# A change to a kernel

A Trainium2 kernel in Tile for eight cores. Each change is traced through the code before it is run; then its result is given, and at the end why.

## The inputs

From the reference program:

~~~python
kernel_name = 'mk_decoder_preln_d1_seqx_r2_166523'
~~~

The reference program's inputs, by name, type and shape, before any split over the cores:

~~~text
x: bfloat16 [16, 256, 1024]
ctx_2048: bfloat16 [16, 256, 1024]
L0_attn_w_q: bfloat16 [1024, 1024]
L0_attn_w_k: bfloat16 [1024, 1024]
L0_attn_w_v: bfloat16 [1024, 1024]
L0_attn_w_o: bfloat16 [1024, 1024]
L0_ffn_A: bfloat16 [8, 64, 1024]
L0_ffn_B: bfloat16 [8, 1024, 64]
L0_ffn_Wr: bfloat16 [8, 1024]
L0_ffn_br: bfloat16 [8]
~~~

## The kernel

This version passes the check below.

~~~python
import numpy as np
import ml_dtypes
from concourse import mybir
from concourse.masks import make_identity
from concourse.libnrt import PhysicalAddress, get_dma_mask_from_physical, logical_to_physical_core_id
F32 = mybir.dt.float32
BF = mybir.dt.bfloat16
U32 = mybir.dt.uint32
AF = mybir.ActivationFunctionType
ALU = mybir.AluOpType
AX = mybir.AxisListType
R8 = ("core_a", "core_b", "hbm")
GROUPS = [list(range(8))]
def input_shard_spec():
    return {
        "x": (R8, None, None),
        "ctx_2048": (R8, None, None),
        "L0_attn_w_q": (R8, None),
        "L0_attn_w_k": (R8, None),
        "L0_attn_w_v": (R8, None),
        "L0_attn_w_o": (R8, None),
        "L0_ffn_A": (None, None, R8),
        "L0_ffn_B": (None, R8, None),
    }
def _rope_tables():
    p = np.arange(128)
    inv = 1.0 / 10000.0 ** ((p % 32).astype(np.float64) / 32)
    ang = inv[:, None] * np.arange(256)[None, :]
    c = np.cos(ang)
    s = np.sin(ang) * np.where(p % 64 < 32, 1.0, -1.0)[:, None]
    return np.concatenate([c, c, s, s, np.eye(128)[p ^ 32]], axis=1).astype(ml_dtypes.bfloat16)
def _phys(logical, node):
    return logical_to_physical_core_id(logical, node, trn_type="TRN2")
def mix(*lists):
    items = []
    for li, l in enumerate(lists):
        for i, f in enumerate(l):
            items.append(((i + 0.5) / len(l), li, f))
    items.sort(key=lambda z: z[:2])
    return [f for _, _, f in items]
def merge(*lists):
    for f in mix(*lists):
        f()
def kernel(tc, ins, outs):
    nc = tc.nc
    V, S, G, T = nc.vector, nc.scalar, nc.gpsimd, nc.tensor
    x, ctx = ins["x"], ins["ctx_2048"]
    out = outs[0]
    xf = x.rearrange("b s d -> (b s) d")
    cf = ctx.rearrange("b s d -> (b s) d")
    from contextlib import ExitStack
    with ExitStack() as es:
        cst = es.enter_context(tc.sbuf_pool(name="cst", bufs=1))
        big = es.enter_context(tc.sbuf_pool(name="big", bufs=1))
        wev = es.enter_context(tc.sbuf_pool(name="wev", bufs=4))
        wk = es.enter_context(tc.sbuf_pool(name="wk", bufs=2))
        ps = es.enter_context(tc.psum_pool(name="ps", bufs=1))
        def p_mm():
            return ps.tile([128, 512], F32, name="mm", tag="mm", bufs=2)
        def p_tr(shape=(128, 8, 128), dt=BF):
            return ps.tile(list(shape), dt, name="tr", tag="tp", bufs=2)
        def p_att():
            return ps.tile([128, 2, 512], F32, name="att", tag="att", bufs=2)
        def p_pv():
            return ps.tile([128, 2, 2, 65], F32, name="pv", tag="tp", bufs=2)
        x_sb = big.tile([128, 4, 1024], BF, name="x_sb")
        x1 = big.tile([128, 4, 1024], F32, name="x1")
        ctxT = big.tile([128, 8, 512], BF, name="ctxT")
        qk = big.tile([128, 2, 8, 512], BF, name="qk", tag="qk", bufs=1)
        qT, kT = qk[:, 0], qk[:, 1]
        vaug = big.tile([128, 4, 16, 66], BF, name="vaug")
        caug = big.tile([128, 4, 16, 66], BF, name="caug")
        ident = cst.tile([128, 128], BF, name="ident")
        mask = cst.tile([128, 256], F32, name="mask")
        sel = cst.tile([128, 8, 128], BF, name="sel")
        rope = cst.tile([128, 1152], BF, name="rope")
        rcos, rsin, rperm = rope[:, 0:512], rope[:, 512:1024], rope[:, 1024:1152]
        iota8 = cst.tile([128, 8], F32, name="iota8")
        wr_nat = cst.tile([8, 1024], BF, name="wr_nat")
        wrT = cst.tile([128, 8, 8], BF, name="wrT")
        br_sb = cst.tile([1, 8], BF, name="br_sb")
        spread8 = cst.tile([8, 512], BF, name="spread8")
        ones1 = cst.tile([1, 128], BF, name="ones1")
        junk = cst.tile([128, 8, 256], BF, name="junk")
        jn = [0]
        sp = tc.sbuf_pool(name="start", bufs=1)
        st = sp.__enter__()
        Sync = mybir.DependencyInfo(mybir.DependencyClass.Sync, mybir.DependencyReason.DATA)
        wnames = ["L0_attn_w_v", "L0_attn_w_q", "L0_attn_w_k", "L0_attn_w_o"]
        wld = [st.tile([128, 1024], BF, name=f"wld{i}") for i in range(4)]
        def ldw(i, h=2):
            c = slice(0, 1024) if h == 2 else slice(h * 512, h * 512 + 512)
            return nc.sync.dma_start(out=wld[i][:, c], in_=ins[wnames[i]][:, c])
        def ldx(t):
            return nc.sync.dma_start(out=x_sb[:, t], in_=xf[t * 128:(t + 1) * 128, :])
        ldw(0, 0)
        ldw(0, 1)
        ldx(0)
        ldw(1)
        ldx(1)
        ldw(2)
        rope_d = nc.inline_tensor(_rope_tables(), name="rope_tab")
        nc.sync.dma_start(out=rope[:], in_=rope_d[:, :])
        cn = st.tile([128, 4, 1024], BF, name="cn")
        a_ld = st.tile([128, 4, 128], BF, name="a_ld")
        b_ld = st.tile([128, 8, 64], BF, name="b_ld")
        is0 = nc.sync.snap(nc.sync.partition_id() == 0)
        S.preload_act_table_set("natural_log_exp_and_others")
        epst = cst.tile([128, 1], F32, name="epst")
        V.memset(epst[:], 1e-5)
        make_identity(nc, ident[:])
        mx = [cst.tile([128, 2, 128], BF, name=f"mx{b}") for b in range(2)]
        def consts():
            G.memset(vaug[:, :, :, 64:65], 1.0)
            G.memset(mask[:], 0.0)
            G.affine_select(mask[:, 128:256], mask[:, 128:256], pattern=[[-1, 128]], compare_op=ALU.is_ge, fill=-1e30, base=0, channel_multiplier=1)
            for m in mx:
                G.memset(m[:], 0.0)
            G.memset(sel[:], 0.0)
            G.affine_select(sel[:], sel[:], pattern=[[-1, 8], [0, 128]], compare_op=ALU.not_equal, fill=-1.0, base=0, channel_multiplier=1)
            G.affine_select(sel[:], sel[:], pattern=[[-1, 8], [0, 128]], compare_op=ALU.not_equal, fill=-1.0, base=-64, channel_multiplier=1)
            G.memset(caug[:, :, :, 64:65], 1.0)
            G.iota(iota8[:], pattern=[[1, 8]], base=0, channel_multiplier=0, allow_small_or_imprecise_dtypes=True)
            G.memset(ones1[:], 1.0)
            G.memset(spread8[:], 1.0)
            G.affine_select(spread8[:], spread8[:], pattern=[[1, 512]], compare_op=ALU.is_ge, fill=0.0, base=0, channel_multiplier=-64)
            G.affine_select(spread8[:], spread8[:], pattern=[[-1, 512]], compare_op=ALU.is_ge, fill=0.0, base=63, channel_multiplier=64)
        def layernorm(src, dst, act=False):
            stat = wk.tile([128, 2, 6], F32, name="bst", tag="bst", bufs=4)
            mv = wk.tile([128, 2], F32, name="mv", tag="mv", bufs=4)
            rstd = wk.tile([128, 1], F32, name="rstd", tag="rstd", bufs=4)
            for h in range(2):
                V.bn_stats(stat[:, h], src[:, h * 512:(h + 1) * 512])
            V.bn_aggr(mv[:], stat[:].rearrange("p a b -> p (a b)"))
            S.activation(rstd[:], mv[:, 1:2], AF.Ln, bias=epst[:])
            S.activation(rstd[:], rstd[:], AF.Exp, scale=-0.5)
            if act:
                nb = wk.tile([128, 1], F32, name="nb", tag="nb", bufs=4)
                V.tensor_scalar(nb[:], mv[:, 0:1], rstd[:], -1.0, ALU.mult, ALU.mult)
                S.activation(dst, src, AF.Identity, bias=nb[:], scale=rstd[:])
            else:
                V.tensor_scalar(dst, src, mv[:, 0:1], rstd[:], ALU.subtract, ALU.mult)
        def layernorm_sums(src, sums, dst):
            nm = wk.tile([128, 1], F32, name="nm", tag="nm", bufs=4)
            sq = wk.tile([128, 1], F32, name="sq", tag="sq", bufs=4)
            rstd = wk.tile([128, 1], F32, name="rstd", tag="rstd", bufs=4)
            jk = wk.tile([128, 1024], BF, name="jk", tag="jk", bufs=1)
            V.tensor_scalar(nm[:], sums[:, 0:1], sums[:, 1:2], -1.0 / 1024, ALU.add, ALU.mult)
            S.activation(jk[:], src, AF.Square, bias=nm[:], accum_out=sq[:])
            S.activation(rstd[:], sq[:], AF.Ln, bias=epst[:], scale=1.0 / 1024)
            S.activation(rstd[:], rstd[:], AF.Exp, scale=-0.5)
            nb = wk.tile([128, 1], F32, name="nb", tag="nb", bufs=4)
            V.tensor_mul(nb[:], nm[:], rstd[:])
            V.tensor_scalar(dst[:, 0:512], src[:, 0:512], nm[:], rstd[:], ALU.add, ALU.mult)
            S.activation(dst[:, 512:1024], src[:, 512:1024], AF.Identity, bias=nb[:], scale=rstd[:])
        def transpose_split(src, dstT, t):
            for h, evac in ((0, V.tensor_copy), (1, S.copy)):
                pt = p_tr((128, 4, 128))
                for k in range(4):
                    T.transpose(pt[:, k], src[:, (4 * h + k) * 128:(4 * h + k + 1) * 128], ident[:])
                evac(dstT[:, 4 * h:4 * h + 4, t * 128:(t + 1) * 128], pt[:])
        def transpose_tok(src, dstT, t, evac):
            pt = p_tr()
            for k in range(8):
                T.transpose(pt[:, k], src[:, k * 128:(k + 1) * 128], ident[:])
            evac(dstT[:, :, t * 128:(t + 1) * 128], pt[:])
        U16 = mybir.dt.uint16
        def dequant(i, h=2):
            g0, g1 = (0, 8) if h == 2 else (4 * h, 4 * h + 4)
            n = g1 - g0
            w = wld[i][:, g0 * 128:g1 * 128]
            sm = st.tile([128, n], F32, name="sm", tag="sm", bufs=2)
            scl = st.tile([128, n], F32, name="scl", tag="scl", bufs=2)
            aw = st.tile([128, n * 128], BF, name="aw", tag="aw", bufs=2)
            sg = st.tile([128, n * 128], U16, name="sg", tag="sg", bufs=2)
            if i == 0:
                S.activation(aw[:], w, AF.Abs, scale=2.0)
                V.tensor_reduce(sm[:], w.rearrange("p (g k) -> p g k", g=n), AX.X, ALU.add, apply_absolute_value=True)
                V.tensor_scalar(scl[:], sm[:], 1.0 / 128, 1e-8, ALU.mult, ALU.max)
            else:
                for g in range(n):
                    c = slice(g * 128, (g + 1) * 128)
                    S.activation(aw[:, c], w[:, c], AF.Abs, scale=2.0, accum_out=sm[:, g:g + 1])
                V.tensor_scalar(scl[:], sm[:], 1.0 / 256, 1e-8, ALU.mult, ALU.max)
            V.tensor_single_scalar(sg[:], w.bitcast(U16), 0x8000, ALU.bitwise_and)
            for q in range(n // 4):
                for g in range(4 * q, 4 * q + 4):
                    c = slice(g * 128, (g + 1) * 128)
                    V.tensor_scalar(w[:, c], aw[:, c], scl[:, g:g + 1], scl[:, g:g + 1], ALU.is_gt, ALU.mult)
                c = slice(q * 512, (q + 1) * 512)
                V.tensor_tensor(sg[:, c], sg[:, c], w[:, c].bitcast(U16), ALU.bitwise_or)
            pt = p_tr((128, n, 128))
            for k in range(n):
                T.transpose(pt[:, k], sg[:, k * 128:(k + 1) * 128].bitcast(BF), ident[:])
            return pt
        wg = [wev.tile([128, 8, 1024], BF, name=f"wg{i}", tag="wev") for i in range(4)]
        wv = wg[0][:].rearrange("p r c -> p (r c)").rearrange("p (h r c) -> p h r c", h=2, r=8)
        xnT1 = big.tile([128, 8, 512], BF, name="xnT", tag="xnT", bufs=2)
        def ln1(t):
            xn = wk.tile([128, 1024], BF, name="xn", tag="xn")
            layernorm(x_sb[:, t], xn[:])
            return lambda: transpose_tok(xn, xnT1, t, S.copy)
        def gather(dst, src, sem):
            inc = cc.remote_dma_broadcast_einops(dst, src, remote_sem=sem, repeat="R p f -> S p R f")
            cc.wait_inc(sem, inc, acquire=[dst])
        class Deq:
            def __init__(self, i, g0, g1):
                self.i, self.g0, self.n = i, g0, g1 - g0
                n = self.n
                self.w = wld[i][:, g0 * 128:g1 * 128]
                self.sm = st.tile([128, n], F32, name="sm", tag="sm", bufs=2)
                self.scl = st.tile([128, n], F32, name="scl", tag="scl", bufs=2)
                self.aw = st.tile([128, n * 128], BF, name="aw", tag="aw", bufs=2)
                self.sg = st.tile([128, n * 128], U16, name="sg", tag="sg", bufs=2)
            def absum(self, a, b):
                for g in range(a, b):
                    c = slice(g * 128, (g + 1) * 128)
                    S.activation(self.aw[:, c], self.w[:, c], AF.Abs, scale=2.0, accum_out=self.sm[:, g:g + 1])
            def absonly(self):
                S.activation(self.aw[:], self.w, AF.Abs, scale=2.0)
            def red(self):
                V.tensor_reduce(self.sm[:], self.w.rearrange("p (g k) -> p g k", g=self.n), AX.X, ALU.add, apply_absolute_value=True)
            def sign(self):
                V.tensor_single_scalar(self.sg[:], self.w.bitcast(U16), 0x8000, ALU.bitwise_and)
            def scale(self, f):
                V.tensor_scalar(self.scl[:], self.sm[:], f / 128, 1e-8, ALU.mult, ALU.max)
            def quant(self, a, b):
                for g in range(a, b):
                    c = slice(g * 128, (g + 1) * 128)
                    V.tensor_scalar(self.w[:, c], self.aw[:, c], self.scl[:, g:g + 1], self.scl[:, g:g + 1], ALU.is_gt, ALU.mult)
            def join(self, a, b):
                c = slice(a * 128, b * 128)
                V.tensor_tensor(self.sg[:, c], self.sg[:, c], self.w[:, c].bitcast(U16), ALU.bitwise_or)
            def trans(self):
                self.pt = p_tr((128, self.n, 128))
                for k in range(self.n):
                    T.transpose(self.pt[:, k], self.sg[:, k * 128:(k + 1) * 128].bitcast(BF), ident[:])
            def send(self, dst, ws, sem):
                S.copy(ws, self.pt[:].rearrange("p a b -> p (a b)"))
                gather(dst, ws, sem)
        class Ln1:
            def __init__(self, t):
                self.t = t
                self.stat = wk.tile([128, 2, 6], F32, name="bst", tag="bst", bufs=4)
                self.mv = wk.tile([128, 2], F32, name="mv", tag="mv", bufs=4)
                self.rstd = wk.tile([128, 1], F32, name="rstd", tag="rstd", bufs=4)
                self.xn = wk.tile([128, 1024], BF, name="xn", tag="xn")
            def stats(self):
                for h in range(2):
                    V.bn_stats(self.stat[:, h], x_sb[:, self.t, h * 512:(h + 1) * 512])
                V.bn_aggr(self.mv[:], self.stat[:].rearrange("p a b -> p (a b)"))
            def rs(self):
                S.activation(self.rstd[:], self.mv[:, 1:2], AF.Ln, bias=epst[:])
                S.activation(self.rstd[:], self.rstd[:], AF.Exp, scale=-0.5)
            def apply(self):
                V.tensor_scalar(self.xn[:], x_sb[:, self.t], self.mv[:, 0:1], self.rstd[:], ALU.subtract, ALU.mult)
            def trans(self):
                transpose_tok(self.xn, xnT1, self.t, S.copy)
        def v_half(t, pm, h, n):
            for k in range(4):
                T.matmul(pm[:], xnT1[:, 4 * h + k, t * 128:(t + 1) * 128], wv[:, h, 4 * n:4 * n + 4, k * 128:(k + 1) * 128], start=h + k == 0, stop=h + k == 4)
        def v_evac(t, pm, n):
            S.copy(vaug[:, t, 8 * n:8 * n + 8, 0:64], pm[:].rearrange("p (h d) -> p h d", d=64))
        EN = mybir.EngineType
        with tc.collective(replica_groups=GROUPS, shared_outs=[w[:] for w in wg[:3]], sems=4) as cc, tc.manual_schedule(engines={EN.DVE, EN.Activation, EN.PE}):
            d0, d1, dq, dk = Deq(0, 0, 4), Deq(0, 4, 8), Deq(1, 0, 8), None
            l0, l1 = Ln1(0), Ln1(1)
            wsv = [st.tile([128, 512], BF, name=f"wsv{h}") for h in range(2)]
            d0.absonly()
            d0.red()
            d0.sign()
            d0.scale(1)
            d1.absonly()
            d1.red()
            d0.quant(0, 4)
            d0.join(0, 4)
            d0.trans()
            d1.sign()
            d1.scale(1)
            dq.absum(0, 3)
            d0.send(wv[:, 0], wsv[0][:], cc.sems[0])
            d1.quant(0, 4)
            d1.join(0, 4)
            d1.trans()
            l0.stats()
            dq.absum(3, 7)
            d1.send(wv[:, 1], wsv[1][:], cc.sems[1])
            trg0 = cc.last_trigger
            dq.absum(7, 8)
            dq.sign()
            dq.scale(0.5)
            l0.rs()
            dq.quant(0, 2)
            l0.apply()
            dk = Deq(2, 0, 8)
            dk.absum(0, 6)
            l0.trans()
            dq.quant(2, 8)
            dq.join(0, 8)
            dk.absum(6, 8)
            dq.trans()
            dq.send(wg[1][:], wld[1][:], cc.sems[2])
            l1.stats()
            l1.rs()
            dk.sign()
            dk.scale(0.5)
            dk.quant(0, 4)
            l1.apply()
            dk.quant(4, 8)
            dk.join(0, 8)
            pv0 = [p_mm(), p_mm()]
            v_half(0, pv0[0], 0, 0)
            v_half(0, pv0[1], 0, 1)
            l1.trans()
            v_half(0, pv0[0], 1, 0)
            dk.trans()
            v_half(0, pv0[1], 1, 1)
            v_evac(0, pv0[0], 0)
            dk.send(wg[2][:], wld[2][:], cc.sems[3])
            v_evac(0, pv0[1], 1)
            trg = cc.last_trigger
        with tc.issue_after(trg0.ins):
            consts()
        _, wq, wkk, wo = wg
        late = ldx(2)
        tc.add_manual_dep(late.ins, trg.ins.name, Sync, reason="weights first")
        with tc.issue_after(late.ins):
            ldx(3)
            ldw(3)
            nc.sync.dma_start(out=cn[:], in_=cf.rearrange("(t p) d -> p t d", p=128))
            nc.sync.dma_start(out=a_ld[:], in_=ins["L0_ffn_A"].rearrange("e r i -> (e r) i").rearrange("(j p) i -> p j i", p=128))
            nc.sync.dma_start(out=b_ld[:], in_=ins["L0_ffn_B"].rearrange("e o r -> o e r"))
            nc.sync.dma_start(out=wr_nat[:], in_=ins["L0_ffn_Wr"][:, :])
            nc.sync.dma_start(out=br_sb[:], in_=ins["L0_ffn_br"][None, :])
        def wo_gather():
            nonlocal_cc = tc.collective(replica_groups=GROUPS, shared_outs=[wg[3][:]], sems=1)
            pt = dequant(3)
            S.copy(wld[3][:], pt[:].rearrange("p a b -> p (a b)"))
            with nonlocal_cc as c2, tc.high_priority():
                inc = c2.remote_dma_broadcast_einops(wg[3][:], wld[3][:], remote_sem=c2.sems[0], repeat="R p f -> S p R f")
                c2.wait_inc(c2.sems[0], inc, acquire=[wg[3][:]])
        def ctx_T(t):
            def f():
                transpose_tok(cn[:, t], ctxT, t, S.copy)
                G.tensor_copy(caug[:, t, :, 0:64], cn[:, t].rearrange("p (h d) -> p h d", d=64))
            return f
        ab = cst.tile([128, 1024], BF, name="ab")
        def ab_T():
            pt = p_tr()
            for j in range(4):
                T.transpose(pt[:, j], a_ld[:, j], ident[:])
                T.transpose(pt[:, 4 + j], b_ld[:].rearrange("p e r -> p (e r)")[:, j * 128:(j + 1) * 128], ident[:])
            S.copy(ab[:], pt[:].rearrange("p a b -> p (a b)"))
            pt = p_tr((128, 8, 8))
            for k in range(8):
                T.transpose(pt[:, k], wr_nat[:, k * 128:(k + 1) * 128], ident[0:8, 0:8])
            S.copy(wrT[:], pt[:])
        def v_list(t):
            l = []
            for n in range(2):
                def f(n=n):
                    pm = p_mm()
                    for k in range(8):
                        T.matmul(pm[:], xnT1[:, k, t * 128:(t + 1) * 128], wv[:, k // 4, 4 * n:4 * n + 4, (k % 4) * 128:(k % 4 + 1) * 128], start=k == 0, stop=k == 7)
                    S.copy(vaug[:, t, 8 * n:8 * n + 8, 0:64], pm[:].rearrange("p (h d) -> p h d", d=64))
                l.append(f)
            return l
        def qk_list(w, dstT, b):
            bc = slice(b * 256, b * 256 + 256)
            l = []
            for j in range(4):
                box = {}
                def f(j=j, box=box):
                    pm = p_mm()
                    for uu in range(2):
                        for k in range(8):
                            T.matmul(pm[:, uu * 256:uu * 256 + 256], w[:, 2 * j + uu, k * 128:(k + 1) * 128], xnT1[:, k, bc], start=k == 0, stop=k == 7)
                    t1 = wk.tile([128, 512], BF, name="t1", tag="t1", bufs=2)
                    S.copy(t1[:], pm[:])
                    t3 = wk.tile([128, 512], BF, name="t3", tag="t3", bufs=2)
                    t4 = wk.tile([128, 512], BF, name="t4", tag="t4", bufs=2)
                    V.tensor_mul(t4[:], t1[:], rsin)
                    G.tensor_mul(t3[:], t1[:], rcos)
                    box.update(t3=t3, t4=t4)
                def g(j=j, box=box):
                    pm = p_mm()
                    T.matmul(pm[:], rperm, box["t4"][:], start=True, stop=True)
                    V.tensor_add(dstT[:, 2 * j:2 * j + 2, bc], box["t3"][:].rearrange("p (a b) -> p a b", a=2), pm[:].rearrange("p (a b) -> p a b", a=2))
                l += [f, g]
            return [l[0], l[2], l[1], l[4], l[3], l[6], l[5], l[7]]
        class Att:
            def __init__(self, qt, kt, va, b):
                self.qt, self.kt, self.va, self.b = qt, kt, va, b
                self.pT, self.mT = {}, {}
            def s(self, p, us):
                def f():
                    q0 = self.b * 256
                    w = 128 + 128 * p
                    sp_ = p_att()
                    for i, u in enumerate(us):
                        for hh in range(2):
                            r = slice(64 * hh, 64 * hh + 64)
                            T.matmul(sp_[:, hh, i * w:(i + 1) * w], self.qt[r, u, q0 + 128 * p:q0 + 128 * p + 128], self.kt[r, u, q0:q0 + w], start=True, stop=True)
                    for i, u in enumerate(us):
                        for hh in range(2):
                            jn[0] += 1
                            V.tensor_tensor_reduce(junk[:, jn[0] % 8, 0:w], sp_[:, hh, i * w:(i + 1) * w], mask[:, 256 - w:256], scale=1.0, scalar=-3e38, op0=ALU.add, op1=ALU.max, accum_out=mx[self.b][:, p, u + 64 * hh:u + 64 * hh + 1])
                return f
            def start(self):
                self.y = lt.tile([128, 2, 1024], BF, name="y", tag="y")
            def m(self, parts=(0, 1)):
                def f():
                    pt = p_tr((128, 2, 128))
                    mT = lt.tile([128, 256], BF, name="mT", tag="mT", bufs=3)
                    for p in parts:
                        T.transpose(pt[:, p], mx[self.b][:, p], ident[:])
                        self.mT[p] = mT
                    V.tensor_copy(mT[:, parts[0] * 128:parts[-1] * 128 + 128], pt[:, parts[0]:parts[-1] + 1].rearrange("p a b -> p (a b)"))
                return f
            def a(self, u, parts=(0, 1)):
                def f():
                    sp_ = p_att()
                    q0 = self.b * 256
                    n = 128 * (len(parts) + (1 in parts))
                    blocks = {(0, 1): [(0, 0, 256, 0), (1, 128, 128, 256)], (0,): [(0, 0, 128, 0)], (1,): [(0, 128, 128, 0), (1, 128, 128, 128)]}[parts]
                    for i, (kk, qf, w, c) in enumerate(blocks):
                        last = i == len(blocks) - 1
                        for hh in range(2):
                            r = slice(64 * hh, 64 * hh + 64)
                            T.matmul(sp_[:, hh, c:c + w], self.kt[r, u, q0 + kk * 128:q0 + kk * 128 + 128], self.qt[r, u, q0 + qf:q0 + qf + w], start=i == 0, stop=False)
                        for hh in range(2):
                            r = slice(64 * hh, 64 * hh + 64)
                            T.matmul(sp_[:, hh, c:c + w], sel[r, u], self.mT[parts[0]][r, qf:qf + w], start=False, stop=last)
                    pT = lt.tile([128, 2, 384], BF, name="pT", tag="pT", bufs=7)
                    S.activation(pT[:, :, 0:n], sp_[:, :, 0:n], AF.Exp, scale=0.125)
                    if parts == (0, 1):
                        dg = pT[:].rearrange("p h (c q) -> p h c q", c=3)[:, :, 0::2, :]
                        G.affine_select(dg, dg, pattern=[[0, 2], [0, 2], [1, 128]], compare_op=ALU.is_ge, fill=0.0, base=0, channel_multiplier=-1)
                    else:
                        dg = pT[:, :, n - 128:n]
                        G.affine_select(dg, dg, pattern=[[0, 2], [1, 128]], compare_op=ALU.is_ge, fill=0.0, base=0, channel_multiplier=-1)
                    self.pT[u] = pT
                return f
            def bb(self, u, parts=(0, 1)):
                def f():
                    pT, va, b, y = self.pT[u], self.va, self.b, self.y
                    pv = p_pv()
                    o = 0 if parts == (1,) else 128
                    for hh in range(2):
                        h = 2 * u + hh
                        if 0 in parts:
                            T.matmul(pv[:, 0, hh], pT[:, hh, 0:128], va[:, 2 * b, h, 0:65], start=True, stop=True)
                        if 1 in parts:
                            T.matmul(pv[:, 1, hh], pT[:, hh, o:o + 128], va[:, 2 * b, h, 0:65], start=True, stop=False)
                            T.matmul(pv[:, 1, hh], pT[:, hh, o + 128:o + 256], va[:, 2 * b + 1, h, 0:65], start=False, stop=True)
                    rc = lt.tile([128, 2, 2], F32, name="rc", tag="rc", bufs=8)
                    pr = slice(parts[0], parts[-1] + 1)
                    V.reciprocal(rc[:, pr], pv[:, pr, :, 64])
                    V.tensor_mul(y[:, pr, u * 128:(u + 1) * 128].rearrange("p a (h d) -> p a h d", d=64), pv[:, pr, :, 0:64], rc[:, pr].unsqueeze(3).to_broadcast([128, len(parts), 2, 64]))
                return f
            def s_list(self, p):
                n = 4 - 2 * p
                return [self.s(p, range(u, u + n)) for u in range(0, 8, n)]
            def at_list(self, parts=(0, 1)):
                l = [self.m(parts), self.a(0, parts), self.a(1, parts)]
                for u in range(8):
                    if u + 2 < 8:
                        l.append(self.a(u + 2, parts))
                    l.append(self.bb(u, parts))
                return l
        def warm(n):
            def f():
                pm = p_mm()
                for _ in range(n):
                    tc.keep_in_program_order(T.matmul(pm[:], ident[:], ctxT[:, 0], start=True, stop=True))
            return f
        def spread(l, n, every=1):
            return [g for i, f in enumerate(l) for g in ([f, warm(n)] if i % every == every - 1 else [f])]
        def o_list(att, xnT2):
            l = []
            for s in range(2):
                t = 2 * att.b + s
                box = {}
                def f0(s=s, box=box):
                    box["yT"] = lt.tile([128, 8, 128], BF, name="yT", tag="yT")
                    transpose_split(att.y[:, s], box["yT"], 0)
                def fn(n, t=t, box=box):
                    pm = p_mm()
                    for k in range(8):
                        T.matmul(pm[:], box["yT"][:, k], wo[:, 4 * n:4 * n + 4, k * 128:(k + 1) * 128], start=k == 0, stop=k == 7)
                    if n == 0:
                        box["sums"] = wk.tile([128, 2], F32, name="sums", tag="sums", bufs=4)
                    V.scalar_tensor_tensor(x1[:, t, n * 512:(n + 1) * 512], pm[:], 1.0, x_sb[:, t, n * 512:(n + 1) * 512], ALU.mult, ALU.add, accum_out=box["sums"][:, n:n + 1])
                def f3(t=t, box=box):
                    box["xn"] = wk.tile([128, 1024], BF, name="xn", tag="xn")
                    layernorm_sums(x1[:, t], box["sums"], box["xn"][:])
                def f4(t=t, box=box):
                    transpose_split(box["xn"], xnT2, t)
                l += [f0, lambda fn=fn: fn(0), lambda fn=fn: fn(1), f3, f4]
            return [l[0], l[1], l[2], l[5], l[3], l[6], l[7], l[4], l[8], l[9]]
        def ffn_list(att, xnT3, s, last=False):
            t = 2 * att.b + s
            b = att.b
            tk = slice(t * 128, (t + 1) * 128)
            box = {}
            def g0():
                sums = wk.tile([128, 2], F32, name="sums", tag="sums", bufs=4)
                for n in range(2):
                    c = slice(n * 512, (n + 1) * 512)
                    V.scalar_tensor_tensor(x1[:, t, c], att.y[:, s, c], 1.0, x1[:, t, c], ALU.mult, ALU.add, accum_out=sums[:, n:n + 1])
                xn = wk.tile([128, 1024], BF, name="xn", tag="xn")
                layernorm_sums(x1[:, t], sums, xn[:])
                box["xn"] = xn
            def g0_last():
                stat = wk.tile([128, 2, 6], F32, name="bst", tag="bst", bufs=4)
                mv = wk.tile([128, 2], F32, name="mv", tag="mv", bufs=4)
                rstd = wk.tile([128, 1], F32, name="rstd", tag="rstd", bufs=4)
                nb = wk.tile([128, 1], F32, name="nb", tag="nb", bufs=4)
                for n in range(2):
                    c = slice(n * 512, (n + 1) * 512)
                    V.tensor_add(x1[:, t, c], att.y[:, s, c], x1[:, t, c])
                    V.bn_stats(stat[:, n], x1[:, t, c])
                box["agg"] = V.bn_aggr(mv[:], stat[:].rearrange("p a b -> p (a b)"))
                S.activation(rstd[:], mv[:, 1:2], AF.Ln, bias=epst[:])
                S.activation(rstd[:], rstd[:], AF.Exp, scale=-0.5)
                box["ln"] = mv, rstd, nb
            def g0_apply():
                mv, rstd, nb = box["ln"]
                V.tensor_scalar(nb[:], mv[:, 0:1], rstd[:], -1.0, ALU.mult, ALU.mult)
                xn = wk.tile([128, 1024], BF, name="xn", tag="xn")
                box["app"] = V.tensor_scalar(xn[:, 0:512], x1[:, t, 0:512], mv[:, 0:1], rstd[:], ALU.subtract, ALU.mult)
                S.activation(xn[:, 512:1024], x1[:, t, 512:1024], AF.Identity, bias=nb[:], scale=rstd[:])
                box["xn"] = xn
            def g1():
                transpose_split(box["xn"], xnT3, t)
            def g2():
                pl = p_tr((128, 8), F32)
                for k in range(8):
                    T.matmul(pl[:], xnT3[:, k, tk], wrT[:, k], start=k == 0, stop=False)
                T.matmul(pl[:], ones1[:], br_sb[:], start=False, stop=True)
                lg = lt.tile([128, 8], F32, name="lg", tag="lg")
                mx = lt.tile([128, 8], F32, name="mx", tag="mx")
                ix = lt.tile([128, 8], U32, name="ix", tag="ix")
                ixf = lt.tile([128, 1], F32, name="ixf", tag="ixf")
                nm = lt.tile([128, 1], F32, name="nm", tag="nm")
                ex = lt.tile([128, 8], F32, name="ex", tag="ex")
                sm = lt.tile([128, 1], F32, name="sm", tag="sm")
                oh = lt.tile([128, 8], BF, name="oh", tag="oh")
                box["oh"], box["gs"] = oh, sm
                V.tensor_copy(lg[:], pl[:])
                V.max(mx[:], lg[:])
                V.max_index(ix[:], mx[:], lg[:])
                V.tensor_copy(ixf[:], ix[:, 0:1])
                V.tensor_scalar(oh[:], iota8[:], ixf[:], None, ALU.is_equal)
                V.tensor_scalar(nm[:], mx[:, 0:1], -1.0, None, ALU.mult)
                S.activation(ex[:], lg[:], AF.Exp, bias=nm[:], accum_out=sm[:])
                V.tensor_scalar(sm[:], sm[:], 64.0, None, ALU.mult)
                V.reciprocal(sm[:], sm[:])
            def g3():
                pt = p_tr((128, 128))
                T.transpose(pt[0:8], box["oh"][:], ident[:])
                oT = lt.tile([8, 128], BF, name="oT", tag="oT")
                V.tensor_copy(oT[:], pt[0:8])
                pk = p_tr((128, 4, 128), F32)
                for j in range(4):
                    T.matmul(pk[:, j], spread8[:, j * 128:(j + 1) * 128], oT[:], start=True, stop=True)
                mk = lt.tile([128, 4, 128], BF, name="mk", tag="mk", bufs=1)
                S.copy(mk[:], pk[:])
                pm = p_mm()
                for j in range(4):
                    for k in range(8):
                        T.matmul(pm[:, j * 128:(j + 1) * 128], wab[:, k, j * 128:(j + 1) * 128], xnT3[:, k, tk], start=k == 0, stop=k == 7)
                box["pm"], box["mk"] = pm, mk
            def g4():
                hT = lt.tile([128, 4, 128], BF, name="hT", tag="hT")
                V.tensor_mul(hT[:], box["pm"][:].rearrange("p (j t) -> p j t", j=4), box["mk"][:])
                box["hT"] = hT
            def g5(p=None, n=2, keep=lambda i: i):
                if p in (None, 0):
                    box["ob"] = lt.tile([128, 1024], BF, name="ob", tag="ob", bufs=3)
                w = 8 // n
                for m in range(n) if p is None else [p]:
                    c = slice(m * w * 128, (m + 1) * w * 128)
                    pm = p_mm()
                    for j in range(4):
                        T.matmul(pm[:, 0:w * 128], box["hT"][:, j], wab[:, w * m:w * m + w, 512 + j * 128:512 + (j + 1) * 128], start=j == 0, stop=j == 3)
                    keep(V.scalar_tensor_tensor(box["ob"][:, c], pm[:, 0:w * 128], box["gs"][:], x1[:, t, c], ALU.mult, ALU.add))
            box["t"], box["apply"] = t, g0_apply
            return [g0_last if last else g0, g1, g2, g3, g4, g5], box
        def cols(n):
            return slice(0, 1024) if n is None else slice(n[0] * 1024 // n[1], (n[0] + 1) * 1024 // n[1])
        def sends(items):
            for arm in tc.SwitchCoreId([mybir.EngineType.Pool], n=256):
                r = arm.logical % 8
                if r:
                    root = _phys(arm.logical - r, arm.node_id_4)
                    pa = PhysicalAddress.from_phys(root, node_id=arm.node_id_4)
                    for t, n, sem in items:
                        gcc.remote_dma(og[t][:, r, cols(n)], obs[t]["ob"][:, cols(n)], remote_sem=gcc.sems[sem], pid=pa.pnc, routing_id=pa.rid, dma_engine_mask=get_dma_mask_from_physical(arm.pa.phys, root))
                else:
                    inc = sum(bin(get_dma_mask_from_physical(_phys(arm.logical + q, arm.node_id_4), arm.pa.phys)).count("1") for q in range(1, 8))
                    for i, (t, n, sem) in enumerate(items):
                        if not entered and not i:
                            gcc.wait_entry_barrier(synchronizes=[g[:] for g in og])
                        gcc.wait_inc(gcc.sems[sem], inc, acquire=[og[t][:, :, cols(n)]])
            entered.append(1)
        def store(t, n=None, own=False):
            c = cols(n)
            dst = out.rearrange("(R b) (s p) d -> p b s R d", b=2, p=128)[:, t // 2, t % 2]
            if own:
                nc.sync.dma_start(out=dst[:, 0, c], in_=obs[t]["ob"][:, c], cond=is0, cond_hint=True)
            else:
                nc.sync.dma_start(out=dst[:, 1:8, c], in_=og[t][:, 1:8, c], cond=is0, cond_hint=True)
        A = [Att(qT, kT, vaug, b) for b in range(2)]
        lt = None
        run = lambda l: [f() for f in l]
        run(v_list(1))
        run(qk_list(wq, qT, 0))
        K0 = qk_list(wkk, kT, 0)
        run(K0[:3])
        wo_gather()
        fin = [ln1(2), ln1(3)]
        ctxs = [ctx_T(t) for t in range(4)]
        Q1, K1 = qk_list(wq, qT, 1), qk_list(wkk, kT, 1)
        sa = A[0].s_list(0) + A[0].s_list(1)
        merge(K0[3:], fin)
        ab_T()
        merge(sa, Q1 + ctxs)
        sp.__exit__(None, None, None)
        lt = es.enter_context(tc.sbuf_pool(name="late", bufs=2, reuse_waits="tile"))
        xnT2 = big.tile([128, 8, 512], BF, name="xnT", tag="xnT", bufs=2)
        C = [Att(xnT2, ctxT, caug, b) for b in range(2)]
        A[0].start()
        merge(A[0].at_list(), K1)
        merge(o_list(A[0], xnT2), A[1].s_list(0) + A[1].s_list(1))
        merge(v_list(2) + v_list(3), C[0].s_list(0) + C[0].s_list(1))
        wab = wev.tile([128, 8, 1024], BF, name="wab", tag="wev")
        with tc.collective(replica_groups=GROUPS, shared_outs=[wab[:]], sems=1) as cc:
            gather(wab[:], ab[:], cc.sems[0])
        A[1].start()
        C[0].start()
        merge(A[1].at_list(), C[0].at_list())
        O1 = o_list(A[1], xnT2)
        C[1].start()
        s0, s1 = C[1].s_list(0), C[1].s_list(1)
        xnT3 = big.tile([128, 8, 512], BF, name="xnT3", tag="xnT", bufs=2)
        (f0, b0), (f1, b1) = ffn_list(C[0], xnT3, 0), ffn_list(C[0], xnT3, 1)
        og = [wev.tile([128, 8, 1024], BF, name=f"og{t}", tag="wev") for t in range(3)] + [big.tile([128, 8, 1024], BF, name="og3", tag="qk", bufs=1)]
        obs = {}
        entered = []
        with tc.collective(replica_groups=GROUPS, shared_outs=[g[:] for g in og], sems=8) as gcc:
            obs[0], obs[1] = b0, b1
            merge(O1[:8], f0[:3])
            merge(O1[8:] + f0[3:] + f1[:4], s0 + mix(C[1].at_list((0,)), s1))
            store(0, own=True)
            sends([(0, None, 0)])
            store(0)
            (f2, b2), (f3, b3) = ffn_list(C[1], xnT3, 0), ffn_list(C[1], xnT3, 1, True)
            obs[2], obs[3] = b2, b3
            merge(C[1].at_list((1,)), f1[4:] + f2[:5])
            store(1, own=True)
            sends([(1, None, 1)])
            store(1)
            with tc.high_priority():
                f3[0]()
            with tc.issue_after(b3["agg"].ins):
                f2[5](0)
            with tc.high_priority():
                b3["apply"]()
            with tc.issue_after(b3["app"].ins):
                f2[5](1)
            store(2, own=True)
            run([warm(2), f3[1], warm(2), f3[2], f3[3], f3[4], warm(3)])
            for q in range(4):
                f3[5](q, 4)
            last = [(2, (0, 2), 2), (2, (1, 2), 3)] + [(3, (q, 4), 4 + q) for q in range(4)]
            sends(last)
            for t, n, _ in last:
                store(t, n)
                if (t, n) == (3, (1, 4)):
                    store(3, own=True)
~~~

## The check

Each version is built for the chip and then run in the instruction-level simulator with its race detector on. The run must end, and the outputs must be finite and agree with the reference within bounds. A version can fail by a data race, a semaphore race, a deadlock, NaN or inf, wrong values, a read of memory that it has not written, or a refusal by the build. The simulator fills memory that was never written with NaN and refuses most reads of bytes that still belong to an earlier tile. Tile gives a tile its slot at its first write; tiles of one tag take their slots in the order in which the code first writes them, while other ready work may be reordered; a deadlock over slots is found when the kernel is built.

## Change 1, to the kernel above

~~~diff
--- before.py
+++ after.py
@@ -618,12 +618,12 @@
         run(qk_list(wq, qT, 0))
         K0 = qk_list(wkk, kT, 0)
         run(K0[:3])
-        wo_gather()
         fin = [ln1(2), ln1(3)]
         ctxs = [ctx_T(t) for t in range(4)]
         Q1, K1 = qk_list(wq, qT, 1), qk_list(wkk, kT, 1)
         sa = A[0].s_list(0) + A[0].s_list(1)
         merge(K0[3:], fin)
+        wo_gather()
         ab_T()
         merge(sa, Q1 + ctxs)
         sp.__exit__(None, None, None)
@@ -651,7 +651,8 @@
         with tc.collective(replica_groups=GROUPS, shared_outs=[g[:] for g in og], sems=8) as gcc:
             obs[0], obs[1] = b0, b1
             merge(O1[:8], f0[:3])
-            merge(O1[8:] + f0[3:] + f1[:4], s0 + mix(C[1].at_list((0,)), s1))
+            merge(f0[3:], O1[8:] + s0)
+            merge(f1[:4], mix(C[1].at_list((0,)), s1))
             store(0, own=True)
             sends([(0, None, 0)])
             store(0)
~~~

### Trace

1. Hunk 1 moves `wo_gather()` from before `fin = [ln1(2), ln1(3)]` to after `merge(K0[3:], fin)`. It touches `wld[3]`, `st` tags `sm`/`scl`/`aw`/`sg`, PSUM tag `tp`, `wg[3]` and one collective semaphore. Hunk 2 splits one merge into `merge(f0[3:], O1[8:] + s0)` and `merge(f1[:4], mix(C[1].at_list((0,)), s1))`. It touches `xnT2`, `mx[1]`, `y`, tags `mm`, `tp`, `att`, `xn`, `mk`, `hT`, `ob`.

2. Hunk 1, slots. `dequant(3)` takes the fifth tile of `aw` and `sg` (bufs=2), after d0, d1, dq, dk. It inherits dq's slot, whose last reader is `dq.trans()` in the manual block. Its `pt` in `tp` is read by `S.copy(wld[3][:], ...)` before `ab_T` asks for more. No `tp` tile stays open across the move: `transpose_tok` evacuates inside its own call.

3. Hunk 1, what now precedes it. `ln1(2)`, `ln1(3)` write `xn` tiles 3 and 4 over tiles 0 and 1, read by `l0.trans()` and `l1.trans()`. K0 is ordered f0, f1, g0 | f2, g1, f3, g2, g3; at most two `t3`/`t4` pairs are open, bufs=2. `dequant` uses none of those.

4. Does a reader of `wo` now come before its gather? The first is `fn` in `o_list(A[0], xnT2)`, after `sp.__exit__`. `c2.wait_inc(..., acquire=[wg[3][:]])` is still earlier in the code. All eight cores run the same order, and each issues its send before its wait, so no cross-core cycle arises.

5. Can the later send still be reading `wld[3]` when the `late` pool reuses `start`? `sp.__exit__` still follows the send, and `late` has `reuse_waits="tile"`; the send is traced as a reader of `wld[3]`. How the collective tracks its local send completion is not printed. The order of send, exit and first `lt` write is unchanged, so the move adds no new pair of accesses here.

6. Hunk 2, first merge. Three items sit at .167, .5, .833; four at .125, .375, .625, .875. The order is O1[8], g3, O1[9], g4, s0[0], g5, s0[1]. O1[8] is `f3` for t=3 and O1[9] its transpose into `xnT2` columns 384–511.

7. Do s0 and s1 find their queries? For C[1], q0=256; s0 reads `xnT2` columns 256–383, token tile 2, written by `l[4]`, which is O1[7] in the earlier merge. s1 reads 384–511, written by O1[9], now wholly before the second merge. Both writers come first.

8. `m((0,))` transposes `mx[1][:, 0]`, whose columns u and u+64 come from both s0 calls (u 0–3, 4–7). Both s0 calls are in the first merge. s1 writes only `mx[1][:, 1]`, read by the later `at_list((1,))`. A[1]'s use of `mx[1]` ended in its `m`, emitted earlier.

9. Could a slot ring lock? `mm` has two: g3's `pm` stays open until g4, and between them only O1[9] runs, using `tp`. Then g5 takes two. In the second merge the list has 17+4=21 items; f1 sits at .125, .375, .625, .875. f1's g3 opens `pm`, left for f1[4]; `s`, `a`, `bb`, `m` use `att` and `tp` only, so nothing else queues on `mm` before that g4.

10. `xn`: f0.g0, O1's t=2, O1[8], f1.g0. Tile three reuses f0.g0's, read by g1 at .5 of the earlier merge; tile four reuses t=2's, read by O1[7]. `mk` (bufs=1): f0.g4 reads it in the first merge, f1.g3 rewrites it in the second. `pT` holds about three of seven.

11. C[1]'s `y` is the fourth `y` tile and takes A[1]'s slot; A[1].y was last read by O1[3], before the first `bb`. PSUM stays 2+2+4=8 banks.

12. `og` slots and `sends`: `wo` is last read by O1[6], still in the earlier merge; g5 fills `ob` before `store(0, own=True)`. `wait_entry_barrier(synchronizes=...)` is untouched.

13. Every function runs once, after its producers, with the same arithmetic. The riskiest access is s1's read of `xnT2` tile 3, closed by `merge(f0[3:], O1[8:] + s0)` standing before it. The forecast is a pass, with a small remainder for the unprinted collective tracking.

Verdict before the run: it passes the check (chance of passing: 88 in 100).

### Result

The version passed the check.

## Why change 1 passed

A near version read memory that it had not written, or went out of bounds:

~~~text
concourse.bass_interp.WorkerFailure: Worker process crashed during simulation: 1 (exit code 1), 2 (exit code 1), 4 (exit code 1), 5 (exit code 1)
Worker 1 raised RuntimeError: Attempt to read data for sbuf tensor xnT_916 (id: 113) accessed memory that's uninitialized
(The other workers' errors are in this exception's `raised`, and on stderr.)
~~~

From that version to this one:

~~~diff
--- before.py
+++ after.py
@@ -619,5 +619,4 @@
         K0 = qk_list(wkk, kT, 0)
         run(K0[:3])
-        wo_gather()
         fin = [ln1(2), ln1(3)]
         ctxs = [ctx_T(t) for t in range(4)]
@@ -625,4 +624,5 @@
         sa = A[0].s_list(0) + A[0].s_list(1)
         merge(K0[3:], fin)
+        wo_gather()
         ab_T()
         merge(sa, Q1 + ctxs)
@@ -652,5 +652,6 @@
             obs[0], obs[1] = b0, b1
             merge(O1[:8], f0[:3])
-            merge(O1[8:] + f0[3:] + f1[:4], s0 + s1 + C[1].at_list((0,)))
+            merge(f0[3:], O1[8:] + s0)
+            merge(f1[:4], mix(C[1].at_list((0,)), s1))
             store(0, own=True)
             sends([(0, None, 0)])
~~~

The place most easily broken is the read of token tile 3 of `xnT2`. `s_list(1)` of `C[1]` reads query columns 384–511, and only `O1[9]`, the final `transpose_split(box["xn"], xnT2, t)`, writes them. `merge` calls its functions in sorted order, so a reader called too early has no producer to wait for; this follows from the code.

In the near version `merge(O1[8:] + f0[3:] + f1[:4], s0 + s1 + C[1].at_list((0,)))` has 9 items against 23. `O1[9]` sits at 1.5/9 = .167, but `s1[0]` at 2.5/23 = .109 and `s1[1]` at 3.5/23 = .152. Two calls therefore read the tile before its write. The message, "sbuf tensor xnT_916 … uninitialized", fits; `xnT1` carries the same name, but the near version differs from the passing starting kernel only in this merge, and the only tile of that name read there is `xnT2`. The place of `wo_gather()` is also cleared by this, since the near version has it where the starting kernel has it.

Here `merge(f0[3:], O1[8:] + s0)` calls `O1[9]` before the next merge, `merge(f1[:4], mix(C[1].at_list((0,)), s1))`, issues any `s1`. The starting kernel was protected more narrowly: its inner `mix` put `s1[0]` at 4.5/23 = .196, just after .167.

The moved `wo_gather()` still precedes the first reader of `wo` and `sp.__exit__`.

On a chip. No chip run of this version is shown, and a pass in the simulator leaves that open.

The trace in hindsight. The forecast was right. Step 7 decided it: s1 reads columns 384–511, "written by O1[9], now wholly before the second merge". The positions in steps 6 and 9 recount correctly.

Step 2 is false in one part: of the `aw` and `sg` slots it says "whose last reader is `dq.trans()`". That holds for `sg`; `aw` is last read by `dq.quant(2, 8)`, which comes earlier, so the conclusion stands.

Step 3 misnumbers the `xn` tiles. `l0`, `l1`, `ln1(2)` and `ln1(3)` take the first four, so counted from zero the last two are tiles 2 and 3, written over tiles 0 and 1; the readers that it names are right.

Step 5 left a doubt about the collective's tracking of its local send, which is not printed. The pass settles that doubt for the simulator only.

To carry over. When interleaved lists are regrouped, recompute each item's merge position and check that the call writing a tile precedes every call reading it; here the first `s1` call against `O1[9]`.
